# A change to a kernel

A Trainium2 kernel in raw Bass. Each change is traced through the code before it is run; then its result is given, and at the end why.

## The inputs

From the reference program:

~~~python
kernel_name = 'mk_xattn_ffn_d2_seqx_r4_66c015'
~~~

The reference program's inputs, by name, type and shape:

~~~text
x: float32 [2, 1024, 256]
ctx_768: float32 [2, 77, 192]
mask_BxS_bf1: bool [2, 1024]
mask_BxS2_bf1: bool [2, 77]
L0_xattn_Wq: float32 [256, 256]
L0_xattn_bq: float32 [256]
L0_xattn_Wkv: float32 [512, 192]
L0_xattn_bkv: float32 [512]
L0_xattn_Wo: float32 [256, 256]
L0_xattn_bo: float32 [256]
L0_ffn_Wg: float32 [8, 256]
L0_ffn_W1: float32 [8, 1024, 256]
L0_ffn_b1: float32 [8, 1024]
L0_ffn_Wo: float32 [256, 512]
L0_ffn_bo: float32 [256]
L1_xattn_Wq: float32 [256, 128]
L1_xattn_Wk: float32 [192, 128]
L1_xattn_Wv: float32 [192, 256]
L1_xattn_W_film_in: float32 [256, 512]
L1_xattn_b_film_in: float32 [512]
L1_xattn_W_film_out: float32 [256, 512]
L1_xattn_b_film_out: float32 [512]
L1_xattn_g_norm_in: float32 [256]
L1_xattn_b_norm_in: float32 [256]
L1_xattn_g_norm_out: float32 [256]
L1_xattn_b_norm_out: float32 [256]
L1_xattn_g_ffn: float32 [256]
L1_xattn_b_ffn: float32 [256]
L1_xattn_W1: float32 [256, 1024]
L1_xattn_b1: float32 [1024]
L1_xattn_W2: float32 [1024, 256]
L1_xattn_b2: float32 [256]
L1_xattn_log_dt: float32 [256]
L1_xattn_A_re: float32 [256, 64]
L1_xattn_A_im: float32 [256, 64]
L1_xattn_C_re: float32 [256, 64]
L1_xattn_C_im: float32 [256, 64]
L1_xattn_D_skip: float32 [256]
L1_xattn_mod_gate: float32 []
L1_ffn_w_gate: float32 [256, 8]
L1_ffn_w_expert: float32 [256, 256]
L1_ffn_b_expert: float32 [256]
~~~

## The kernel

This version passes the check below. Parts that the changes do not touch are left out, as marked.

~~~python
import math
from contextlib import ExitStack
import concourse.bass as bass
from concourse import mybir
P = 128
NB, L, D = 2, 1024, 256
NT, TB = NB * L // P, L // P
KD = D // P
BLK = 512
NBLK = NB * L // BLK
S2, DC = 77, 192
CC = DC // 2
H0, DH0 = 16, 16
HG = 8
GW = HG * S2
BW = GW // 2
NCH = 5
NE, HID0 = 8, 512
H1, DH1, TOPK = 4, 32, 32
SW = H1 * S2
NS = 64
R = 32
HID1 = 1024
CAP = 100.0
BIAS_ROW = 96
NSEL = 2
ST = (NSEL * NB * L + NE * (P - 1)) // P
FLOOR = -0.5 + 1.0 / 512
KCH, KPARTS = 4, 9
KW = 32
ARENA = 37360
BROWS = 2 * 32 + NE
HUGE = 1.0e30
TAKEN = -3.0e38
ROUND = 1.5 * 2.0 ** 23
EPS = 1e-5
# ... lines 37 to 40 left out
ALU = mybir.AluOpType
ACT = mybir.ActivationFunctionType
AX = mybir.AxisListType.X
ENGINES = ("sync", "scalar", "vector", "gpsimd", "tensor")
class Steps:
    def __init__(self, eng, sem):
        self.eng, self.sem, self.n = eng, sem, 0
    def done(self, ins):
        self.n += 1
        ins.then_inc(self.sem, 1)
    def settle(self):
        self.eng.wait_ge(self.sem, self.n)
def build(nc, d, out, last="F"):
    ctx = ExitStack()
    with ctx:
        def sb(name, shape, dt=F32):
            return ctx.enter_context(nc.sbuf_tensor(name, shape, dt))
        def sem(name):
            return ctx.enter_context(nc.semaphore(name))
        stages = "ABCDEF"[:"ABCDEF".index(last) + 1]
        ps = ctx.enter_context(nc.psum_tensor("ps", [P, 8, BLK], F32))
        X = sb("X", [P, NT, D])
        ident = sb("ident", [P, P])
# ... lines 64 to 69 left out
        sgn = sb("sgn", [P, 1])
# ... lines 71 to 85 left out
        mv = sb("mv", [P, 2 * TB, 2])
        rstd = sb("rstd", [P, 2 * TB])
        arena = sb("arena", [P, ARENA])
        class Region:
            def __init__(self, at=0):
                self.at = at
            def take(self, *dims):
                n = math.prod(dims)
                v = arena[:, self.at:self.at + n]
                self.at += n
                assert self.at <= ARENA, self.at
                names = "abcd"[:len(dims)]
                if len(dims) > 1:
                    kw = {c: k for c, k in zip(names, dims)}
                    v = v.rearrange(f"p ({' '.join(names)}) -> p {' '.join(names)}", **kw)
                return v
# ... lines 102 to 117 left out
        KT = rb.take(R, NS)
# ... lines 119 to 139 left out
        KS0r, KS0i, KSCr, KSCi = (rk.take(4, D) for _ in range(4))
        KS0n, KSCn = rk.take(D), rk.take(D)
        DF = rk.take(4, L)
# ... lines 143 to 147 left out
        rc = Region(keep_k)
        U, XIN = rc.take(NT, D), rc.take(NT, D)
        AT, VW = rc.take(NT * P), rc.take(NB, 2, 2 * D)
        keep_c = rc.at
        uT = rc.take(KD, L)
        wqk = rc.take(KD, NB, SW)
        kb1 = rc.take(NB, SW)
        vT1 = rc.take(KD, NB * S2)
        k1T = rc.take(NB * S2)
        maskb = rc.take(NB, SW)
        tmask = rc.take(NT)
        Sc, Rk, Ex = rc.take(2, SW), rc.take(2, SW), rc.take(2, SW)
        top = rc.take(2, H1, TOPK)
        smC = rc.take(2, 3, H1)
        a77 = rc.take(2, S2)
        xn = rc.take(2, D)
        KL = rc.take(L // P, D)
        rd = Region(keep_c)
        DI = rd.take(8, BLK)
        YF = rd.take(4, 4, D)
# ... lines 168 to 178 left out
        scr_z = nc.dram_tensor("scr_z", [NT * P, D], F32, kind="Internal").ap()
        scr_y = nc.dram_tensor("scr_y", [ST * P, D], F32, kind="Internal").ap()
        scr_k = nc.dram_tensor("scr_k", [L, D], F32, kind="Internal").ap()
        names = """x_in consts_in wA_in wB_in wC_in wE_in rows_in kparam_in dft_in
# ... lines 183 to 190 left out
            exC_in exC attn_ready AT_ps AT_sb film_ps xin_ready maskC vw_zero bfilm_in
# ... lines 192 to 197 left out
        def load(eng, dst, src, signal):
            eng.dma_start(dst, src).then_inc(s[signal], 16)
        def prow(name):
            return d[name].rearrange("(o d) -> o d", o=1).broadcast_to([P, D])
        def chunked(name, k):
            return d[name].rearrange("(k p) n -> p k n", k=k)
        block = ctx.enter_context(nc.Block())
        ends = {e: 0 for e in ENGINES}
        def stage_end(name, eng):
            ends[name] += 1
            eng.drain().then_inc(s["stage_end"], 1)
            eng.wait_ge(s["stage_end"], len(ENGINES) * ends[name])
        def ln_stats(v, own, src, n, at, signal, bs=0):
            for j in range(n):
                own.done(v.bn_stats(bstat[:, bs + j, :], src(j)))
            own.settle()
            for j in range(n):
                ins = v.bn_aggr(mv[:, at + j, :], bstat[:, bs + j, :])
            ins.then_inc(s[signal], 1)
        def ln_rstd(p, own, n, at, stats, count, signal):
            p.wait_ge(s[stats], count)
            own.done(p.tensor_scalar(rstd[:, at:at + n], mv[:, at:at + n, 1], EPS, None, ALU.add))
            own.settle()
            p.tensor_tensor(rstd[:, at:at + n], rstd[:, at:at + n], neghalf[:, 0:n], ALU.pow).then_inc(s[signal], 1)
        def normalise(v, dst, src, k):
            return v.tensor_scalar(dst, src, mv[:, k, 0:1], rstd[:, k:k + 1], ALU.subtract, ALU.mult)
        def chan(i, c):
            v = kp[:, i, :].rearrange("p (j c) -> p j c", j=2)[:, :, c * 16:(c + 1) * 16]
            return v.unsqueeze(3).broadcast_to([P, 2, 16, R])
        def bank(i, n=BLK):
            return ps[:, i, 0:n]
# ... lines 229 to 311 left out
        def _(pe):
            def mm(o, l, r, first, final):
                return pe.matmul(o, l, r, start=first, stop=final)
# ... lines 315 to 332 left out
            for b in range(NB):
# ... lines 334 to 352 left out
                NU = 2 * TB
# ... lines 354 to 410 left out
                def turn_x(u):
                    pe.wait_ge(s[f"gx{u % 2}"], 16 * (u // 2 + 1))
                    if u:
                        pe.wait_ge(s["xTg_sb"], u)
                    for k in range(KD):
                        ins = pe.transpose(ps[:, 6, k * P:(k + 1) * P],
                                           xg[:, u % 2, k * P:(k + 1) * P], ident[:])
                    ins.then_inc(s["xTg_ps"], 1)
# ... lines 419 to 466 left out
            if "C" in stages:
# ... lines 468 to 488 left out
                for b in range(NB):
                    for t in range(TB):
                        n = b * TB + t
                        pe.wait_ge(s["u_ready"], n + 1)
                        if n >= 2:
                            pe.wait_ge(s["uT_sb"], n - 1)
                        for k in range(KD):
                            ins = pe.transpose(ps[:, n % 2, k * P:(k + 1) * P], U[:, n, k * P:(k + 1) * P], ident[:])
                        ins.then_inc(s["uT_ps"], 1)
                    for step in range(TB + 1):
                        if step < TB:
                            n, t = b * TB + step, step
                            pe.wait_ge(s["uT_sb"], n + 1)
                            if n >= 2:
                                pe.wait_ge(s["sC_read"], n - 1)
                            for k in range(KD):
                                ins = mm(bank(2 + n % 2, SW), uT[:, k, t * P:(t + 1) * P], wqk[:, k, b, :], k == 0, k == KD - 1)
                            ins.then_inc(s["sC_ps"], 1)
                        if step >= 1:
                            n = b * TB + step - 1
                            pe.wait_ge(s["attn_ready"], n + 1)
                            if n:
                                pe.wait_ge(s["AT_sb"], n)
                            pe.transpose(ps[0:S2, 4, 0:P], a77[:, n % 2, :], ident[:]).then_inc(s["AT_ps"], 1)
                            pe.wait_ge(s["AT_sb"], n + 1)
                            if n >= 2:
                                pe.wait_ge(s["xin_ready"], n - 1)
                            mm(bank(6 + n % 2), AT[0:BIAS_ROW + 1, n * P:(n + 1) * P], VW[0:BIAS_ROW + 1, b, 0, :], True, True)\
                                .then_inc(s["film_ps"], 1)
                            if b == 0:
                                m = step - 1
                                if m == 0:
                                    pe.wait_ge(s["k_in"], 16)
                                    pe.wait_ge(s["dft_in"], 16)
                                else:
                                    pe.wait_ge(s["ks_done"], m)
                                for k in range(4):
                                    ins = mm(bank(5), DF[:, k, m * P:(m + 1) * P],
                                             KL.rearrange("p (j k) n -> p j k n", j=2)[:, :, k, :], k == 0, k == 3)
                                ins.then_inc(s["ks_ps"], 1)
# ... lines 529 to 560 left out
                def turn_E(i):
                    for t in range(4):
                        n = i * 4 + t
                        pe.wait_ge(s["zE_ready"], n + 1)
                        if n >= 2:
                            pe.wait_ge(s["xTE_sb"], n - 1)
                        for k in range(KD):
                            ins = pe.transpose(ps[:, n % 2, k * P:(k + 1) * P], xnE[:, t, k * P:(k + 1) * P], ident[:])
                        ins.then_inc(s["xTE_ps"], 1)
# ... lines 570 to 617 left out
        def _(a):
            own = Steps(a, s["own_a"])
            def copy(o, i):
                return a.activation(o, i, ACT.Copy)
# ... lines 622 to 633 left out
            for b in range(NB):
# ... lines 635 to 645 left out
                NU = 2 * TB
# ... lines 647 to 661 left out
            if "B" in stages:
# ... lines 663 to 675 left out
                own.done(a.activation(kp[:, 11, :], kp[:, 9, :], ACT.Sin, scale=-two_pi, bias=halfpi[:]))
                a.activation(kp[:, 12, :], kp[:, 7, :], ACT.Sin, scale=math.pi).then_inc(s["kp_exp"], 1)
                a.wait_ge(s["lgB_exp0"], 1)
                a.activation(rt[1], rt[0], ACT.Exp).then_inc(s["lgB_exp"], 1)
                def put_x(u):
                    a.wait_ge(s["xTg_ps"], u + 1)
                    if u >= 2:
                        a.wait_ge(s["h_ps"], u - 1)
                    copy(xTg[:, u % 2, :, :].rearrange("p k c -> p (k c)"), ps[:, 6, 0:D])\
                        .then_inc(s["xTg_sb"], 1)
                put_x(0)
                for st in range(ST + 2):
# ... lines 688 to 695 left out
                    if 0 <= st - 1 < ST:
                        u = st - 1
                        a.wait_ge(s["gT_ps"], u + 1)
                        if u >= 2:
                            a.wait_ge(s["yB_ps"], u - 1)
                        copy(gT[:, u % 2, :, :].rearrange("p f c -> p (f c)"), bank(4)).then_inc(s["gT_sb"], 1)
                    c, part = st // KPARTS, st % KPARTS
                    if 1 <= c <= KCH and part < 2:
# ... lines 704 to 713 left out
                    if c < KCH and part == 3:
                        a.wait_ge(s["kv_arg"], 2 * c + 2)
                        for mag in (Pr, Qr):
                            a.activation(mag, mag, ACT.Exp).then_inc(s["mag_ready"], 1)
                stage_end("scalar", a)
            if "C" in stages:
                a.wait_ge(s["prepC_ps"], 1)
                copy(k1T[:, :], bank(0, NB * S2)).then_inc(s["prepC_sb"], 1)
                for g in range(2):
                    a.wait_ge(s["prepC_ps"], 2 + g)
                    copy(vT1[:, g, :], bank(1 + g, NB * S2)).then_inc(s["prepC_sb"], 1)
                for b in range(NB):
                    for g in range(2):
                        a.wait_ge(s["prepC_ps"], 4 + 2 * b + g)
                        copy(wqk[:, g, b, :], bank(4 + 2 * b + g, SW)).then_inc(s["prepC_sb"], 1)
                for b in range(NB):
                    for t in range(TB):
                        n = b * TB + t
                        a.wait_ge(s["uT_ps"], n + 1)
                        if b and t == 0:
                            a.wait_ge(s["sC_ps"], TB)
                        copy(uT[:, :, t * P:(t + 1) * P], ps[:, n % 2, 0:D].rearrange("p (k c) -> p k c", k=KD))\
                            .then_inc(s["uT_sb"], 1)
                    for t in range(TB):
                        n = b * TB + t
                        a.wait_ge(s["exC_in"], n + 1)
                        a.activation(Ex[:, n % 2, :], Ex[:, n % 2, :], ACT.Exp).then_inc(s["exC"], 1)
                        a.wait_ge(s["AT_ps"], n + 1)
                        if n == 0:
                            a.wait_ge(s["maskC"], 1)
                        copy(AT[0:S2, n * P:(n + 1) * P], ps[0:S2, 4, 0:P]).then_inc(s["AT_sb"], 1)
                        if b == 0:
                            a.wait_ge(s["ks_ps"], t + 1)
                            copy((KS0r, KS0i)[t // 4][:, t % 4, :], ps[:, 5, 0:D]).then_inc(s["ks_sb"], 1)
                stage_end("scalar", a)
            if "D" in stages:
                for n in range(NB * 4):
                    a.wait_ge(s["xf_ps"], n + 1)
                    if n:
                        a.wait_ge(s["yf_ready"], n)
                    copy(XS, ps[:, 0:4, 0:D]).then_inc(s["xf_sb"], 1)
                stage_end("scalar", a)
            if "E" in stages:
                def put_xT(i):
                    for t in range(4):
                        a.wait_ge(s["xTE_ps"], i * 4 + t + 1)
                        if t == 0 and i:
                            a.wait_ge(s["hE_ps"], 8 * i)
                        copy(xT[:, :, t * P:(t + 1) * P], ps[:, t % 2, 0:D].rearrange("p (k c) -> p k c", k=KD))\
                            .then_inc(s["xTE_sb"], 1)
                def put_zTF(i):
                    for t in range(4):
                        a.wait_ge(s["zTF_ps"], i * 4 + t + 1)
                        if t == 0 and i:
                            a.wait_ge(s["yF_ps"], 4 * i)
                        copy(zTF[:, :, t * P:(t + 1) * P], ps[:, 6, 0:D].rearrange("p (k c) -> p k c", k=KD))\
                            .then_inc(s["zTF_sb"], 1)
                put_xT(0)
                for i in range(NBLK):
                    for f in range(HID1 // P):
# ... lines 774 to 777 left out
                        if f == 0 and i:
                            a.wait_ge(s["oE_ps"], 4 * i)
                        a.activation(hT[:, f, :], bank(2 + n % 2), ACT.Gelu, bias=b1p[:, f:f + 1]).then_inc(s["hE_sb"], 1)
                    if i + 1 < NBLK:
                        put_xT(i + 1)
                    if i and "F" in stages:
                        put_zTF(i - 1)
            if "F" in stages:
                put_zTF(NBLK - 1)
                a.wait_ge(s["lgF"], 1)
                a.activation(fs[:, 1], fs[:, 0], ACT.Exp).then_inc(s["lgF_exp"], 1)
        @block.gpsimd
        def _(p):
            own = Steps(p, s["own_p"])
            def add_oE(n):
                p.wait_ge(s["oE_ready"], n + 1)
                p.wait_ge(s["xbE"], n + 1)
                p.tensor_tensor(X[:, n, :], X[:, n, :], oE[:, n % 2, :], ALU.add).then_inc(s["xE_done"], 1)
# ... lines 796 to 800 left out
            for b in range(NB):
                ln_rstd(p, own, TB, 0, "lnA_stats", b + 1, "lnA_rstd")
                p.wait_ge(s["zA_ready"], (b + 1) * TB)
                for t in range(TB):
                    T = b * TB + t
# ... lines 806 to 841 left out
            if "C" in stages:
                own.done(p.memset(AT[:, :], 0.0))
                own.settle()
                p.memset(AT[BIAS_ROW:BIAS_ROW + 1, :], 1.0).then_inc(s["maskC"], 1)
                p.wait_ge(s["maskC"], 1)
                for b in range(NB):
                    ln_rstd(p, own, TB, 0, "lnC_stats", b + 1, "lnC_rstd")
                    ln_rstd(p, own, TB, TB, "lnU_stats", b + 1, "lnU_rstd")
                stage_end("gpsimd", p)
            if "D" in stages:
                for b in range(NB):
                    for m in range(4):
# ... lines 854 to 857 left out
                        kn = KS0n if m == 0 else KS0r[:, m, :]
                        p.tensor_tensor(pt_[:, 0, :], XS[:, 2, :], KS0r[:, m, :], ALU.mult).then_inc(s["pr_p"], 1)
                        p.tensor_tensor(pt_[:, 1, :], XS[:, 3, :], KS0i[:, m, :], ALU.mult).then_inc(s["pr_p"], 1)
                        p.tensor_tensor(pt_[:, 2, :], XS[:, 2, :], KS0i[:, m, :], ALU.mult).then_inc(s["pr_p"], 1)
                        p.tensor_tensor(pt_[:, 3, :], XS[:, 3, :], kn, ALU.mult).then_inc(s["pr_p"], 1)
                    p.wait_ge(s["xf_ps"], 4 * b + 4)
                    for t in range(TB):
                        T = b * TB + t
                        p.tensor_tensor(XIN[:, T, :], XIN[:, T, :], rows[:, DSKIP, :], ALU.mult).then_inc(s["xskip"], 1)
                stage_end("gpsimd", p)
            if "E" in stages:
# ... lines 869 to 886 left out
        def _(v):
            own = Steps(v, s["own_v"])
            def tt(o, x, y, op):
                own.done(v.tensor_tensor(o, x, y, op))
            def ts(o, x, c1, c2, op0, op1=ALU.bypass):
                own.done(v.tensor_scalar(o, x, c1, c2, op0, op1) if c2 is not None else v.tensor_scalar(o, x, c1, None, op0))
            def stt(o, x, c, y, op0, op1):
                return v.scalar_tensor_tensor(out=o, in0=x, scalar=c, in1=y, op0=op0, op1=op1)
            def bc(x, n):
                return x.unsqueeze(2).broadcast_to([x.shape[0], x.shape[1], n])
            def earlier_tiles(a, b, totals):
                own.done(v.memset(a, 0.0))
                own.settle()
                own.done(v.tensor_copy(a[:, 1:NT, :], totals[:, 0:NT - 1, :]))
                own.settle()
                shift = 1
                while shift < NT:
                    own.done(v.tensor_copy(b[:, 0:shift, :], a[:, 0:shift, :]))
                    tt(b[:, shift:NT, :], a[:, shift:NT, :], a[:, 0:NT - shift, :], ALU.add)
                    own.settle()
                    a, b, shift = b, a, 2 * shift
                return a
# ... lines 909 to 917 left out
            for b in range(NB):
# ... lines 919 to 924 left out
                NU = 2 * TB
                for step in range(NU + 4):
# ... lines 927 to 943 left out
                    if step >= 4 and step % 2 == 1:
                        T = b * TB + (step - 5) // 2
# ... lines 946 to 949 left out
            if "B" in stages:
# ... lines 951 to 970 left out
                ARE, AIM, CRE, CIM, LOGDT, DT, AR, TURN, TH, ABS, SIN, COS, SINH = range(13)
                q = lambda i: kp[:, i, :]
                def op(o, x, y, kind):
                    tt(q(o), q(x), q(y), kind)
                    own.settle()
                def turns(o, r, x):
                    ts(r, x, ROUND, -ROUND, ALU.add, ALU.add)
                    own.settle()
                    tt(o, x, r, ALU.subtract)
                    own.settle()
# ... lines 981 to 1025 left out
                def red(o, x, kind):
                    own.done(v.tensor_reduce(o, x, AX, kind))
                    own.settle()
                def tts(o, x, y, kind):
                    tt(o, x, y, kind)
                    own.settle()
                def recip(o, x):
                    own.done(v.reciprocal(o, x))
                    own.settle()
# ... lines 1035 to 1107 left out
                def turns4(o, r):
                    ts(r, o, ROUND, -ROUND, ALU.add, ALU.add)
                    own.settle()
                    tt(o, o, r, ALU.subtract)
                    own.settle()
                    return stt(r, o, -1.0, o, ALU.mult, ALU.max)
                def quads(x):
                    return x.rearrange("p (j c k) -> p j c k", j=2, k=R)
                def flat(x):
                    return x.rearrange("p c k -> p (c k)")
# ... lines 1118 to 1158 left out
                for T in range(NT):
                    v.wait_ge(s[f"gy{T % 2}"], 32 * (T // 2 + 1))
                    own.done(stt(X[:, T, :], yg[:, T % 2, 0, :], cw[:, 0, T:T + 1], X[:, T, :], ALU.mult, ALU.add))
                    own.settle()
                    stt(X[:, T, :], yg[:, T % 2, 1, :], cw[:, 1, T:T + 1], X[:, T, :], ALU.mult, ALU.add).then_inc(s["xB_done"], 1)
                stage_end("vector", v)
            if "C" in stages:
                v.wait_ge(s["wC_in"], 16 * 6)
                v.memset(VW[:], 0.0).then_inc(s["vw_zero"], 1)
                for b in range(NB):
                    ts(maskb[:, b, :].rearrange("p (h k) -> p h k", h=H1),
# ... lines 1170 to 1172 left out
                for b in range(NB):
                    v.tensor_tensor(kb1[:, b, :].rearrange("p (h k) -> p h k", h=H1),
                                    k1T[:, b * S2:(b + 1) * S2].unsqueeze(1).broadcast_to([P, H1, S2]),
                                    bc(mask32[:], S2), ALU.mult).then_inc(s["prepC_v"], 1)
                v.wait_ge(s["bfilm_in"], 16 * NB)
                for b in range(NB):
                    for io in range(2):
# ... lines 1180 to 1195 left out
                for b in range(NB):
                    ln_stats(v, own, lambda j: X[:, b * TB + j, :], TB, 0, "lnC_stats")
                    v.wait_ge(s["lnC_rstd"], b + 1)
                    for t in range(TB):
                        normalise(v, U[:, b * TB + t, :], X[:, b * TB + t, :], t).then_inc(s["u_ready"], 1)
                    v.wait_ge(s["u_ready"], (b + 1) * TB)
                    ln_stats(v, own, lambda j: U[:, b * TB + j, :], TB, TB, "lnU_stats")
                    v.wait_ge(s["lnU_rstd"], b + 1)
                    for step in range(TB + 1):
                        if step < TB:
                            n, par = b * TB + step, step % 2
                            S, Rr, E = Sc[:, par, :], Rk[:, par, :], Ex[:, par, :]
                            hv = lambda x: x.rearrange("p (h k) -> p h k", h=H1)
                            v.wait_ge(s["sC_ps"], n + 1)
                            stt(S, bank(2 + n % 2, SW), 1.0 / math.sqrt(DH1), maskb[:, b, :], ALU.mult, ALU.add)\
                                .then_inc(s["sC_read"], 1)
                            v.wait_ge(s["sC_read"], n + 1)
                            for r in range(TOPK // 8):
                                cur = S if r == 0 else Rr
                                for h in range(H1):
                                    own.done(v.max(top[:, par, h, 8 * r:8 * r + 8], hv(cur)[:, h, :]))
                                own.settle()
                                if r == 0:
                                    v.tensor_tensor(hv(E), hv(S), bc(top[:, par, :, 0], S2), ALU.subtract)\
                                        .then_inc(s["exC_in"], 1)
                                for h in range(H1):
                                    own.done(v.match_replace(hv(Rr)[:, h, :], top[:, par, h, 8 * r:8 * r + 8],
                                                             hv(cur)[:, h, :], TAKEN))
                                own.settle()
                            v.wait_ge(s["exC"], n + 1)
                            own.done(stt(E, Rr, TAKEN / 1.5, E, ALU.is_le, ALU.mult))
                            own.settle()
                            own.done(v.tensor_reduce(smC[:, par, 0, :], hv(E), AX, ALU.add))
                            own.settle()
                            own.done(v.reciprocal(smC[:, par, 1, :], smC[:, par, 0, :]))
                            own.settle()
                            ts(smC[:, par, 2, :], smC[:, par, 1, :], tmask[:, n:n + 1], None, ALU.mult)
                            own.settle()
                            tt(hv(E), hv(E), bc(smC[:, par, 2, :], S2), ALU.mult)
                            own.settle()
                            if n >= 2:
                                v.wait_ge(s["AT_ps"], n - 1)
                            v.tensor_reduce(a77[:, par, :], E.rearrange("p (h k) -> p k h", h=H1), AX, ALU.add)\
                                .then_inc(s["attn_ready"], 1)
                        if step >= 1:
                            n = b * TB + step - 1
                            par = n % 2
                            if b == 0:
                                m = step - 1
                                v.wait_ge(s["ks_sb"], m + 1)
                                stt((KSCr, KSCi)[m // 4][:, m % 4, :], (KS0r, KS0i)[m // 4][:, m % 4, :], sgn[:, 0:1],
                                    ps[:, 5, D:2 * D], ALU.mult, ALU.add).then_inc(s["ks_done"], 1)
                            own.done(normalise(v, xn[:, par, :], U[:, n, :], TB + step - 1))
                            own.settle()
                            v.wait_ge(s["film_ps"], n + 1)
                            tt(xn[:, par, :], xn[:, par, :], ps[:, 6 + n % 2, 0:D], ALU.mult)
                            own.settle()
                            v.tensor_tensor(XIN[:, n, :], xn[:, par, :], ps[:, 6 + n % 2, D:2 * D], ALU.add)\
                                .then_inc(s["xin_ready"], 1)
# ... lines 1255 to 1261 left out
            if "D" in stages:
                for b in range(NB):
                    for m in range(4):
# ... lines 1265 to 1268 left out
                        Y, T = (lambda r: YF[:, m, r, :]), (lambda r: tmpD[:, r, :])
# ... lines 1270 to 1283 left out
                    for t in range(TB):
                        n = b * TB + t
                        T = tmpD[:, 4 + n % 2, :]
# ... lines 1287 to 1296 left out
            if "E" in stages:
                v.wait_ge(s["b1p_ps"], 1)
                v.tensor_tensor(b1p, ps[:, 7, 0:HID1 // P], b1[:], ALU.add).then_inc(s["b1p_sb"], 1)
                ts(w1[:, 0, :], w1[:, 0, :], gb_ffn[:, 0, 0:1], None, ALU.mult)
                v.tensor_scalar(w1[:, 1, :], w1[:, 1, :], gb_ffn[:, 0, 1:2], None, ALU.mult).then_inc(s["w1s"], 1)
                def front_E(i):
                    ln_stats(v, own, lambda j: U[:, 4 * i + j, :], 4, 0, "lnE_stats")
                    v.wait_ge(s["lnE_rstd"], i + 1)
                    if i:
                        v.wait_ge(s["xTE_ps"], 4 * i)
                    for t in range(4):
                        normalise(v, xnE[:, t, :], U[:, 4 * i + t, :], t).then_inc(s["zE_ready"], 1)
                    for t in range(4):
                        own.done(v.tensor_tensor(U[:, 4 * i + t, :], U[:, 4 * i + t, :], rows[:, B2, :], ALU.add))
                    own.settle()
                def add_E(n):
                    v.wait_ge(s["oE_ps"], n + 1)
                    v.tensor_tensor(U[:, n, :], U[:, n, :], ps[:, 4 + n % 2, 0:D], ALU.add).then_inc(s["oE_read"], 1)
                    v.wait_ge(s["oE_read"], n + 1)
                    ln_stats(v, own, lambda j: U[:, n, :], 1, 8 + n % 2, "lnO_stats", bs=TB + n % 2)
                def norm_E(n):
                    v.wait_ge(s["lnO_rstd"], n + 1)
                    if n >= 2:
                        v.wait_ge(s["xE_done"], n - 1)
                    own.done(normalise(v, oE[:, n % 2, :], U[:, n, :], 8 + n % 2))
                    own.settle()
                    v.tensor_tensor(oE[:, n % 2, :], oE[:, n % 2, :], rows[:, GNO, :], ALU.mult).then_inc(s["oE_ready"], 1)
                def front_F(i):
                    v.wait_ge(s["xE_done"], 4 * i + 4)
                    ln_stats(v, own, lambda j: X[:, 4 * i + j, :], 4, 4, "lnF_stats", bs=4)
                    v.wait_ge(s["lnF_rstd"], i + 1)
                    if i:
                        v.wait_ge(s["zTF_ps"], 4 * i)
                    for t in range(4):
                        normalise(v, zF[:, t, :], X[:, 4 * i + t, :], 4 + t).then_inc(s["zF_ready"], 1)
                def back_F(i):
                    for t in range(4):
                        n = 4 * i + t
                        v.wait_ge(s["yF_ps"], n + 1)
                        tt(yF[:, n, :], ps[:, 7, 0:D], rows[:, BEXP, :], ALU.add)
                        v.tensor_copy(lg[:, n, :], ps[:, 7, D:D + NE]).then_inc(s["yF_sb"], 1)
# ... lines 1338 to 1381 left out
def host_inputs(inp):
    import numpy as np
    A = {k: np.ascontiguousarray(np.asarray(x)) for k, x in inp.items()}
# ... lines 1385 to 1392 left out
    o["c_desc8"] = np.tile(np.arange(NE, 0, -1, dtype=np.float32), (P, 4))
    o["c_ramps"] = np.tile(np.concatenate([R * np.arange(R), np.arange(R)]).astype(np.float32), (P, 1))
    N = L
# ... lines 1396 to 1406 left out
    def columns(*v):
        return np.concatenate([x.reshape(-1, P) for x in v]).T
# ... lines 1409 to 1415 left out
    o["c_iota"] = np.tile(np.arange(P, dtype=np.float32), (P, 1))
# ... lines 1417 to 1432 left out
def kernel(**inputs):
    import concourse.bacc as bacc
    from concourse.bass_utils import run_bass_kernel_spmd
    nc = bacc.Bacc("TRN2", target_bir_lowering=False, num_devices=1)
    arrays = host_inputs(inputs)
    d = {k: nc.dram_tensor(f"in_{k}", a.shape, mybir.dt.from_np(a.dtype), kind="ExternalInput").ap()
         for k, a in arrays.items()}
    out = nc.dram_tensor("out", (NB, L, D), F32, kind="ExternalOutput").ap()
    build(nc, d, out)
    r = run_bass_kernel_spmd(nc, [{f"in_{k}": a for k, a in arrays.items()}], core_ids=[0])
    return r.results[0]["out"]
~~~

## The check

Each version is built for the chip and then run in the instruction-level simulator with its race detector on. The run must end, and the outputs must be finite and agree with the reference within bounds. A version can fail by a data race, a semaphore race, a deadlock, NaN or inf, wrong values, a read of memory that it has not written, or a refusal by the build. The simulator fills memory that was never written with NaN and refuses most reads of bytes that still belong to an earlier tile.

## Change 1, to the kernel above

~~~diff
--- before.py
+++ after.py
@@ -28,7 +28,7 @@
 FLOOR = -0.5 + 1.0 / 512
 KCH, KPARTS = 4, 9
 KW = 32
-ARENA = 37360
+ARENA = 37328
 BROWS = 2 * 32 + NE
 HUGE = 1.0e30
 TAKEN = -3.0e38
@@ -83,8 +83,8 @@
         mgate = sb("mgate", [P, 1])
         tmask8, vmask8 = sb("tmask8", [P, NT], U8), sb("vmask8", [P, NB, S2], U8)
         bstat = sb("bstat", [P, TB + 2, 6])
-        mv = sb("mv", [P, 2 * TB, 2])
-        rstd = sb("rstd", [P, 2 * TB])
+        mv = sb("mv", [P, 3 * TB, 2])
+        rstd = sb("rstd", [P, 3 * TB])
         arena = sb("arena", [P, ARENA])
         class Region:
             def __init__(self, at=0):
@@ -149,17 +149,17 @@
         U, XIN = rc.take(NT, D), rc.take(NT, D)
         AT, VW = rc.take(NT * P), rc.take(NB, 2, 2 * D)
         keep_c = rc.at
-        uT = rc.take(KD, L)
+        uT = rc.take(2, KD, P)
         wqk = rc.take(KD, NB, SW)
+        filmS = Region(rc.at).take(2, 2 * D)
         kb1 = rc.take(NB, SW)
         vT1 = rc.take(KD, NB * S2)
         k1T = rc.take(NB * S2)
         maskb = rc.take(NB, SW)
         tmask = rc.take(NT)
         Sc, Rk, Ex = rc.take(2, SW), rc.take(2, SW), rc.take(2, SW)
-        top = rc.take(2, H1, TOPK)
-        smC = rc.take(2, 3, H1)
-        a77 = rc.take(2, S2)
+        top, topx = rc.take(2, H1, TOPK), rc.take(2, H1, TOPK)
+        smC = rc.take(2, 4, H1)
         xn = rc.take(2, D)
         KL = rc.take(L // P, D)
         rd = Region(keep_c)
@@ -188,7 +188,7 @@
             gx0 gx1 xTg_ps xTg_sb h_ps sig_ready g_ready gT_ps gT_sb yB_ps yB_ready ys0 ys1 gy0 gy1 xB_done
             kp_exp kp_par kv_arg mag_ready k_trig k_sin k_used k_ps k_sb k_out k_in w2_in wfilm_in ks_ps ks_sb ks_done
             lnC_stats lnC_rstd u_ready uT_ps uT_sb lnU_stats lnU_rstd prepC_ps prepC_sb prepC_v sC_ps sC_read
-            exC_in exC attn_ready AT_ps AT_sb film_ps xin_ready maskC vw_zero bfilm_in
+            top_neg top_full exC ex_sum rec_ready weighted xn_ready film_sb attn_ready AT_ps AT_sb film_ps xin_ready maskC vw_zero bfilm_in
             dfi_in xf_ps xf_sb xf_read pr_p pr_v yf_ready yd_ps xskip xt_ready
             lnE_stats lnE_rstd zE_ready xTE_ps xTE_sb b1p_ps b1p_sb w1s hE_ps hE_sb oE_ps oE_read
             lnO_stats lnO_rstd oE_ready xbE xE_done
@@ -486,46 +486,52 @@
                             ins = mm(ps[0:S2, 2 * b + io, :], vT1[:, g, b * S2:(b + 1) * S2], wfilm[:, g, io, :], g == 0, g == 1)
                         ins.then_inc(s["prepC_ps"], 1)
                 pe.wait_ge(s["prepC_v"], 6)
-                for b in range(NB):
-                    for t in range(TB):
-                        n = b * TB + t
-                        pe.wait_ge(s["u_ready"], n + 1)
+                def turn_u(n):
+                    pe.wait_ge(s["u_ready"], n + 1)
+                    if n >= 2:
+                        pe.wait_ge(s["uT_sb"], n - 1)
+                    for k in range(KD):
+                        ins = pe.transpose(ps[:, n % 2, k * P:(k + 1) * P], U[:, n, k * P:(k + 1) * P], ident[:])
+                    ins.then_inc(s["uT_ps"], 1)
+                def scores(n):
+                    pe.wait_ge(s["uT_sb"], n + 1)
+                    if n >= 2:
+                        pe.wait_ge(s["sC_read"], n - 1)
+                    for k in range(KD):
+                        ins = mm(bank(2 + n % 2, SW), uT[:, n % 2, k, :], wqk[:, k, n // TB, :], k == 0, k == KD - 1)
+                    ins.then_inc(s["sC_ps"], 1)
+                turn_u(0)
+                turn_u(1)
+                scores(0)
+                for step in range(NT + 1):
+                    if step + 2 < NT:
+                        turn_u(step + 2)
+                    if step + 1 < NT:
+                        scores(step + 1)
+                    if 1 <= step <= 8:
+                        m = step - 1
+                        if m == 0:
+                            pe.wait_ge(s["k_in"], 16)
+                            pe.wait_ge(s["dft_in"], 16)
+                        else:
+                            pe.wait_ge(s["ks_done"], m)
+                        for k in range(4):
+                            ins = mm(bank(5), DF[:, k, m * P:(m + 1) * P],
+                                     KL.rearrange("p (j k) n -> p j k n", j=2)[:, :, k, :], k == 0, k == 3)
+                        ins.then_inc(s["ks_ps"], 1)
+                    if step >= 1:
+                        n = step - 1
+                        pe.wait_ge(s["attn_ready"], n + 1)
+                        if n:
+                            pe.wait_ge(s["AT_sb"], n)
+                        for h in range(H1):
+                            ins = mm(ps[0:S2, 4, 0:P], Ex[:, n % 2, h * S2:(h + 1) * S2], ident[:], h == 0, h == H1 - 1)
+                        ins.then_inc(s["AT_ps"], 1)
+                        pe.wait_ge(s["AT_sb"], n + 1)
                         if n >= 2:
-                            pe.wait_ge(s["uT_sb"], n - 1)
-                        for k in range(KD):
-                            ins = pe.transpose(ps[:, n % 2, k * P:(k + 1) * P], U[:, n, k * P:(k + 1) * P], ident[:])
-                        ins.then_inc(s["uT_ps"], 1)
-                    for step in range(TB + 1):
-                        if step < TB:
-                            n, t = b * TB + step, step
-                            pe.wait_ge(s["uT_sb"], n + 1)
-                            if n >= 2:
-                                pe.wait_ge(s["sC_read"], n - 1)
-                            for k in range(KD):
-                                ins = mm(bank(2 + n % 2, SW), uT[:, k, t * P:(t + 1) * P], wqk[:, k, b, :], k == 0, k == KD - 1)
-                            ins.then_inc(s["sC_ps"], 1)
-                        if step >= 1:
-                            n = b * TB + step - 1
-                            pe.wait_ge(s["attn_ready"], n + 1)
-                            if n:
-                                pe.wait_ge(s["AT_sb"], n)
-                            pe.transpose(ps[0:S2, 4, 0:P], a77[:, n % 2, :], ident[:]).then_inc(s["AT_ps"], 1)
-                            pe.wait_ge(s["AT_sb"], n + 1)
-                            if n >= 2:
-                                pe.wait_ge(s["xin_ready"], n - 1)
-                            mm(bank(6 + n % 2), AT[0:BIAS_ROW + 1, n * P:(n + 1) * P], VW[0:BIAS_ROW + 1, b, 0, :], True, True)\
-                                .then_inc(s["film_ps"], 1)
-                            if b == 0:
-                                m = step - 1
-                                if m == 0:
-                                    pe.wait_ge(s["k_in"], 16)
-                                    pe.wait_ge(s["dft_in"], 16)
-                                else:
-                                    pe.wait_ge(s["ks_done"], m)
-                                for k in range(4):
-                                    ins = mm(bank(5), DF[:, k, m * P:(m + 1) * P],
-                                             KL.rearrange("p (j k) n -> p j k n", j=2)[:, :, k, :], k == 0, k == 3)
-                                ins.then_inc(s["ks_ps"], 1)
+                            pe.wait_ge(s["film_sb"], n - 1)
+                        mm(bank(6 + n % 2), AT[0:BIAS_ROW + 1, n * P:(n + 1) * P], VW[0:BIAS_ROW + 1, n // TB, 0, :], True, True)\
+                            .then_inc(s["film_ps"], 1)
                 stage_end("tensor", pe)
             if "D" in stages:
                 for b in range(NB):
@@ -726,25 +732,42 @@
                     for g in range(2):
                         a.wait_ge(s["prepC_ps"], 4 + 2 * b + g)
                         copy(wqk[:, g, b, :], bank(4 + 2 * b + g, SW)).then_inc(s["prepC_sb"], 1)
-                for b in range(NB):
-                    for t in range(TB):
-                        n = b * TB + t
-                        a.wait_ge(s["uT_ps"], n + 1)
-                        if b and t == 0:
-                            a.wait_ge(s["sC_ps"], TB)
-                        copy(uT[:, :, t * P:(t + 1) * P], ps[:, n % 2, 0:D].rearrange("p (k c) -> p k c", k=KD))\
-                            .then_inc(s["uT_sb"], 1)
-                    for t in range(TB):
-                        n = b * TB + t
-                        a.wait_ge(s["exC_in"], n + 1)
-                        a.activation(Ex[:, n % 2, :], Ex[:, n % 2, :], ACT.Exp).then_inc(s["exC"], 1)
-                        a.wait_ge(s["AT_ps"], n + 1)
-                        if n == 0:
-                            a.wait_ge(s["maskC"], 1)
-                        copy(AT[0:S2, n * P:(n + 1) * P], ps[0:S2, 4, 0:P]).then_inc(s["AT_sb"], 1)
-                        if b == 0:
-                            a.wait_ge(s["ks_ps"], t + 1)
-                            copy((KS0r, KS0i)[t // 4][:, t % 4, :], ps[:, 5, 0:D]).then_inc(s["ks_sb"], 1)
+                def put_uT(n):
+                    a.wait_ge(s["uT_ps"], n + 1)
+                    if n >= 2:
+                        a.wait_ge(s["sC_ps"], n - 1)
+                    copy(uT[:, n % 2, :, :].rearrange("p k c -> p (k c)"), ps[:, n % 2, 0:D]).then_inc(s["uT_sb"], 1)
+                put_uT(0)
+                put_uT(1)
+                for n in range(NT + 1):
+                    if n < NT:
+                        a.wait_ge(s["top_neg"], n + 1)
+                        if n >= 2:
+                            a.wait_ge(s["AT_ps"], n - 1)
+                        for h in range(H1):
+                            a.activation(Ex[:, n % 2, h * S2:(h + 1) * S2], Sc[:, n % 2, h * S2:(h + 1) * S2], ACT.Exp,
+                                         bias=smC[:, n % 2, 3, h:h + 1]).then_inc(s["exC"], 1)
+                        if n + 2 < NT:
+                            put_uT(n + 2)
+                        a.wait_ge(s["top_full"], n + 1)
+                        if n >= 2:
+                            a.wait_ge(s["ex_sum"], 4 * (n - 1))
+                        for h in range(H1):
+                            a.activation(topx[:, n % 2, h, :], top[:, n % 2, h, :], ACT.Exp, bias=smC[:, n % 2, 3, h:h + 1],
+                                         accum_out=smC[:, n % 2, 0, h:h + 1]).then_inc(s["ex_sum"], 1)
+                    if n:
+                        T = n - 1
+                        if T < TB:
+                            a.wait_ge(s["ks_ps"], T + 1)
+                            copy((KS0r, KS0i)[T // 4][:, T % 4, :], ps[:, 5, 0:D]).then_inc(s["ks_sb"], 1)
+                        a.wait_ge(s["AT_ps"], T + 1)
+                        if T == 0:
+                            a.wait_ge(s["maskC"], 2)
+                        copy(AT[0:S2, T * P:(T + 1) * P], ps[0:S2, 4, 0:P]).then_inc(s["AT_sb"], 1)
+                        a.wait_ge(s["film_ps"], T + 1)
+                        if T >= 2:
+                            a.wait_ge(s["xin_ready"], T - 1)
+                        copy(filmS[:, T % 2, :], bank(6 + T % 2)).then_inc(s["film_sb"], 1)
                 stage_end("scalar", a)
             if "D" in stages:
                 for n in range(NB * 4):
@@ -840,13 +863,36 @@
                             .then_inc(s[f"gy{T % 2}"], 16)
                 stage_end("gpsimd", p)
             if "C" in stages:
-                own.done(p.memset(AT[:, :], 0.0))
-                own.settle()
+                p.memset(AT[:, :], 0.0).then_inc(s["maskC"], 1)
+                p.wait_ge(s["maskC"], 1)
                 p.memset(AT[BIAS_ROW:BIAS_ROW + 1, :], 1.0).then_inc(s["maskC"], 1)
-                p.wait_ge(s["maskC"], 1)
-                for b in range(NB):
+                p.wait_ge(s["maskC"], 2)
+                def rstd_u(b):
                     ln_rstd(p, own, TB, 0, "lnC_stats", b + 1, "lnC_rstd")
-                    ln_rstd(p, own, TB, TB, "lnU_stats", b + 1, "lnU_rstd")
+                    ln_rstd(p, own, TB, TB * (b + 1), "lnU_stats", b + 1, "lnU_rstd")
+                rstd_u(0)
+                for step in range(1, NT + 2):
+                    if step >= 2:
+                        n = step - 2
+                        p.wait_ge(s["film_sb"], n + 1)
+                        p.wait_ge(s["xn_ready"], n + 1)
+                        own.done(p.tensor_tensor(xn[:, n % 2, :], xn[:, n % 2, :], filmS[:, n % 2, 0:D], ALU.mult))
+                        own.settle()
+                        p.tensor_tensor(XIN[:, n, :], xn[:, n % 2, :], filmS[:, n % 2, D:2 * D], ALU.add)\
+                            .then_inc(s["xin_ready"], 1)
+                    if step == 3:
+                        rstd_u(1)
+                    if step <= NT:
+                        n = step - 1
+                        hE = Ex[:, n % 2, :].rearrange("p (h k) -> p h k", h=H1)
+                        p.wait_ge(s["rec_ready"], n + 1)
+                        p.wait_ge(s["exC"], 4 * (n + 1))
+                        p.tensor_tensor(hE, hE, smC[:, n % 2, 2, :].unsqueeze(2).broadcast_to([P, H1, S2]), ALU.mult)\
+                            .then_inc(s["weighted"], 1)
+                        if n >= 2:
+                            p.wait_ge(s["xin_ready"], n - 1)
+                        p.tensor_scalar(xn[:, n % 2, :], U[:, n, :], mv[:, TB + n, 0:1], rstd[:, TB + n:TB + n + 1],
+                                        ALU.subtract, ALU.mult).then_inc(s["xn_ready"], 1)
                 stage_end("gpsimd", p)
             if "D" in stages:
                 for b in range(NB):
@@ -1193,65 +1239,63 @@
                             tt(sc, sc, rows[r97, GNI, :], ALU.mult)
                             own.settle()
                         v.nop().then_inc(s["prepC_v"], 1)
-                for b in range(NB):
+                def front_u(b):
                     ln_stats(v, own, lambda j: X[:, b * TB + j, :], TB, 0, "lnC_stats")
                     v.wait_ge(s["lnC_rstd"], b + 1)
                     for t in range(TB):
                         normalise(v, U[:, b * TB + t, :], X[:, b * TB + t, :], t).then_inc(s["u_ready"], 1)
                     v.wait_ge(s["u_ready"], (b + 1) * TB)
-                    ln_stats(v, own, lambda j: U[:, b * TB + j, :], TB, TB, "lnU_stats")
-                    v.wait_ge(s["lnU_rstd"], b + 1)
-                    for step in range(TB + 1):
-                        if step < TB:
-                            n, par = b * TB + step, step % 2
-                            S, Rr, E = Sc[:, par, :], Rk[:, par, :], Ex[:, par, :]
-                            hv = lambda x: x.rearrange("p (h k) -> p h k", h=H1)
-                            v.wait_ge(s["sC_ps"], n + 1)
-                            stt(S, bank(2 + n % 2, SW), 1.0 / math.sqrt(DH1), maskb[:, b, :], ALU.mult, ALU.add)\
-                                .then_inc(s["sC_read"], 1)
-                            v.wait_ge(s["sC_read"], n + 1)
-                            for r in range(TOPK // 8):
-                                cur = S if r == 0 else Rr
-                                for h in range(H1):
-                                    own.done(v.max(top[:, par, h, 8 * r:8 * r + 8], hv(cur)[:, h, :]))
-                                own.settle()
-                                if r == 0:
-                                    v.tensor_tensor(hv(E), hv(S), bc(top[:, par, :, 0], S2), ALU.subtract)\
-                                        .then_inc(s["exC_in"], 1)
-                                for h in range(H1):
-                                    own.done(v.match_replace(hv(Rr)[:, h, :], top[:, par, h, 8 * r:8 * r + 8],
-                                                             hv(cur)[:, h, :], TAKEN))
-                                own.settle()
-                            v.wait_ge(s["exC"], n + 1)
-                            own.done(stt(E, Rr, TAKEN / 1.5, E, ALU.is_le, ALU.mult))
+                    ln_stats(v, own, lambda j: U[:, b * TB + j, :], TB, TB * (b + 1), "lnU_stats")
+                    v.wait_ge(s["lnU_stats"], b + 1)
+                hv = lambda x: x.rearrange("p (h k) -> p h k", h=H1)
+                front_u(0)
+                for step in range(NT + 1):
+                    if step == 3:
+                        front_u(1)
+                    n, par = step, step % 2
+                    S, Rr = Sc[:, par, :], Rk[:, par, :]
+                    if n < NT:
+                        v.wait_ge(s["sC_ps"], n + 1)
+                        if n >= 2:
+                            v.wait_ge(s["exC"], 4 * (n - 1))
+                        stt(S, bank(2 + n % 2, SW), 1.0 / math.sqrt(DH1), maskb[:, n // TB, :], ALU.mult, ALU.add)\
+                            .then_inc(s["sC_read"], 1)
+                        v.wait_ge(s["sC_read"], n + 1)
+                    for r in range(TOPK // 8):
+                        if n < NT:
+                            cur = S if r == 0 else Rr
+                            for h in range(H1):
+                                ins = v.max(top[:, par, h, 8 * r:8 * r + 8], hv(cur)[:, h, :])
+                                if r == 3 and h == H1 - 1:
+                                    ins.then_inc(s["top_full"], 1)
+                                    v.wait_ge(s["top_full"], n + 1)
+                                else:
+                                    own.done(ins)
                             own.settle()
-                            own.done(v.tensor_reduce(smC[:, par, 0, :], hv(E), AX, ALU.add))
+                            if r == 0:
+                                v.tensor_scalar(smC[:, par, 3, :], top[:, par, :, 0], -1.0, None, ALU.mult)\
+                                    .then_inc(s["top_neg"], 1)
+                            for h in range(H1):
+                                own.done(v.match_replace(hv(Rr)[:, h, :], top[:, par, h, 8 * r:8 * r + 8],
+                                                         hv(cur)[:, h, :], TAKEN))
                             own.settle()
-                            own.done(v.reciprocal(smC[:, par, 1, :], smC[:, par, 0, :]))
+                        if r == 0 and n:
+                            q_ = smC[:, 1 - par]
+                            v.wait_ge(s["ex_sum"], 4 * n)
+                            own.done(v.reciprocal(q_[:, 1, :], q_[:, 0, :]))
                             own.settle()
-                            ts(smC[:, par, 2, :], smC[:, par, 1, :], tmask[:, n:n + 1], None, ALU.mult)
-                            own.settle()
-                            tt(hv(E), hv(E), bc(smC[:, par, 2, :], S2), ALU.mult)
-                            own.settle()
-                            if n >= 2:
-                                v.wait_ge(s["AT_ps"], n - 1)
-                            v.tensor_reduce(a77[:, par, :], E.rearrange("p (h k) -> p k h", h=H1), AX, ALU.add)\
-                                .then_inc(s["attn_ready"], 1)
-                        if step >= 1:
-                            n = b * TB + step - 1
-                            par = n % 2
-                            if b == 0:
-                                m = step - 1
-                                v.wait_ge(s["ks_sb"], m + 1)
-                                stt((KSCr, KSCi)[m // 4][:, m % 4, :], (KS0r, KS0i)[m // 4][:, m % 4, :], sgn[:, 0:1],
-                                    ps[:, 5, D:2 * D], ALU.mult, ALU.add).then_inc(s["ks_done"], 1)
-                            own.done(normalise(v, xn[:, par, :], U[:, n, :], TB + step - 1))
-                            own.settle()
-                            v.wait_ge(s["film_ps"], n + 1)
-                            tt(xn[:, par, :], xn[:, par, :], ps[:, 6 + n % 2, 0:D], ALU.mult)
-                            own.settle()
-                            v.tensor_tensor(XIN[:, n, :], xn[:, par, :], ps[:, 6 + n % 2, D:2 * D], ALU.add)\
-                                .then_inc(s["xin_ready"], 1)
+                            v.tensor_scalar(q_[:, 2, :], q_[:, 1, :], tmask[:, n - 1:n], None, ALU.mult)\
+                                .then_inc(s["rec_ready"], 1)
+                    if n:
+                        E = Ex[:, 1 - par, :]
+                        v.wait_ge(s["weighted"], n)
+                        stt(E, Rk[:, 1 - par, :], TAKEN / 1.5, E, ALU.is_le, ALU.mult).then_inc(s["attn_ready"], 1)
+                    if 1 <= step <= 8:
+                        m = step - 1
+                        v.wait_ge(s["ks_sb"], m + 1)
+                        stt((KSCr, KSCi)[m // 4][:, m % 4, :], (KS0r, KS0i)[m // 4][:, m % 4, :], sgn[:, 0:1],
+                            ps[:, 5, D:2 * D], ALU.mult, ALU.add).then_inc(s["ks_done"], 1)
+                v.wait_ge(s["ks_done"], 8)
                 for re, im, ny in ((KS0r, KS0i, KS0n), (KSCr, KSCi, KSCn)):
                     own.done(v.tensor_copy(ny, re[:, 0, :]))
                     own.settle()
~~~

### Trace

1. The hunks in order.
- `ARENA` drops by 32 floats. `mv` and `rstd` grow to 24 slots (+16 and +8 floats).
- Arena: `uT` becomes (2, KD, P). `filmS` aliases from `kb1` onward. `topx` is new, `smC` gets 4 rows, `a77` goes.
- Semaphores: `exC_in` goes. `top_neg`, `top_full`, `ex_sum`, `rec_ready`, `weighted`, `xn_ready` and `film_sb` come.
- PE: one pipeline over 16 tiles. Banks 0/1 hold transposes, 2/3 scores, 4 AT, 5 ks, 6/7 film. AT is now four accumulating matmuls.
- ACT: `put_uT`, per-head Exp, a summed Exp of `top`, copies of ks, AT and film.
- Pool: `rstd_u`, weighting of `Ex`, `xn`, `XIN`.
- Vector: `front_u`, top-k, reciprocal, masking, ks combination.

2. Space. `uT` falls from 2048 to 512 floats, `top`/`topx` add 256, `smC` adds 8 and `a77` frees 154, so `rc` shrinks by 1426. The other tensors grow by 24 while the arena gives back 32. Which region sets the maximum is in left-out lines, so the assert cannot be summed. The `rc` side is smaller.

3. Does `filmS` hit live data? It spans 1024 floats: `kb1` 616, `vT1` 308, then 100 of the 154 in `k1T`. `maskb` begins at 1078, so it is untouched. PE reads `kb1` and `vT1` in the prep. Vector reads `k1T` before its `prepC_v` increments, and PE waits for `prepC_v` 6. The first write is ACT's copy after `film_ps` 1, which PE issues after all of that. The matmuls complete in order, so the alias is closed.

4. Banks 0/1 and `uT`. `turn_u(2)` waits `uT_sb` 1, so bank 0 has been copied. `put_uT(2)` waits `sC_ps` 1, so `scores(0)` has read slot 0. `turn_u(15)` waits `uT_sb` 14, tile 13, the previous user of bank 1. `scores(n)` waits `sC_read` n-1, which frees bank 2+n%2.

5. Banks 4 to 7. AT matmuls for n wait `AT_sb` n. Each computes `Ex` slice transposed times identity, started at h 0 and summed over four heads: shape 77 by 128, the old reduce plus transpose. Bank 5: ACT reads the first half and signals `ks_sb`, Vector waits for it before reading the second, and PE waits `ks_done` m. No two engines meet there. Film n waits `film_sb` n-1, the copy of tile n-2. ACT's copy T waits `xin_ready` T-1, so Pool has finished `filmS` slot T%2.

6. Could the mid-loop `front_u(1)` deadlock? Vector at step 3 waits `lnC_rstd` 2. Pool reaches `rstd_u(1)` at step 3 after `film_sb` 2. That needs ACT iteration 2, T=1: `ks_ps` 2, `AT_ps` 2, `film_ps` 2. Those need `ks_done` 1 and `attn_ready` 2, from Vector steps 1 and 2. `attn_ready` 2 needs `weighted` 2, Pool step 2, which needs `film_sb` 1 and `rec_ready` 2. Vector gives `rec_ready` 2 at step 2 after `ex_sum` 8 from ACT iteration 1. Every supplier comes before step 3. Tile 8's `u_ready` 9 is first wanted by `turn_u(8)` at PE step 6, after `front_u(1)`. At the end, Vector step 16 waits `ex_sum` 64 and `weighted` 16, and Pool step 17 waits `film_sb` 16; ACT's iteration 16 supplies it. No cycle.

7. Softmax buffers. `Sc` slot: Vector waits `exC` 4(n-1), so tile n-2 was read. `top` slot: the previous Vector step waited `ex_sum` 4(n-1), covering tile n-2. `smC` row 0 is rewritten by ACT after `top_full` n+1, which follows the settled reciprocal of tile n-2. Row 2 was read by Pool before `weighted`, which Vector has waited on. `Ex` is rewritten after `AT_ps` n-1. Summing exp over the 32 `top` values gives the same denominator as summing the selected entries. These closures all name a wait.

8. `maskC` now goes to 2: the whole memset, then the bias row. ACT waits 2 before its first `AT` write, and PE reads `AT` after `AT_sb`. Operands: Pool touches only SBUF. The film product comes through `filmS`, written by ACT, which may read PSUM. The Exp bias is a `[P,1]` pointer, which ScalarE takes.

9. `mv` and `bstat`. `lnU` for b=0 fills slots 8 to 15 and for b=1 slots 16 to 23, matching `mv[:, TB + n]` for n 0 to 15. `bstat` is reused after a wait on `lnC_rstd` or on `lnU_stats`. `mv` is written by Vector, and Pool waits `lnU_stats` inside `ln_rstd` before any `xn`.

10. Who orders `rstd[:, TB + n]`? The writer is Pool's own last instruction in `ln_rstd`: `p.tensor_tensor(rstd..., ALU.pow).then_inc(s[signal], 1)`, signalling `lnU_rstd`. The removed Vector line `v.wait_ge(s["lnU_rstd"], b + 1)` was the wait on it. In the new printed code nothing waits on `lnU_rstd`. The added Vector wait names `lnU_stats`, and the new reader is on Pool.

11. Pool's first trip: `rstd_u(0)` ends with the pow over `rstd[:, 8:16]`. Its previous `own.settle()` covers only the EPS add. At step 1 Pool waits `rec_ready` 1 and `exC` 4, issues the weighting, then issues `p.tensor_scalar(xn..., rstd[:, TB + n:TB + n + 1], ...)` with n=0. Could `rec_ready` 1 carry the pow's completion indirectly? Its chain is `ex_sum` 4, `top_full` 1, `sC_ps` 1, `uT_sb`, `u_ready`, `lnC_rstd` 1. The last is the earlier pow, over slots 0 to 7. `exC` has the same ancestry. Nothing in the chain follows the `lnU` pow. The weighting in between is not waited on by Pool before the read.

12. Does Pool's program order suffice? The GPSIMD Engine Reference of the Trainium skill says completion gates whatever waits on an instruction's semaphore and does not hold back the next Pool instruction. Its measured stale case is across cores, and here each core reads its own 16 partitions, so silicon might give the right value. That page does not state that program order makes the same-core read safe. The kernel's own dependent Pool pairs are all separated by a wait: EPS add and pow by `own.settle()`, the two memsets by `maskC`, `xn` by `xn_ready`. This pair alone has none. Timing would probably let the pow finish long before, so the values need not be wrong, but the write and read have no ordering increment.

13. Later trips: tile 1 at step 2 reads slot 9. Before it, `weighted` 1 has been waited on by Vector and leads to `film_sb` 1, so the pow is behind a later Pool completion. For b=1 the pow at step 3 is read by tile 8 at step 9, after several `own.settle()` waits. The exposed read is tile 0.

14. Remaining places: `xn` is rewritten after `xin_ready` n-1. `KS0r` and `KSCr` are final by `ks_done` 8 before Vector copies `ny`. The `KL` load is in left-out lines.

15. Weighing: banks, slots and progress hold. The one uncovered dependence is the `lnU` pow into `rstd` followed by Pool's tile 0 `xn` read, whose only wait was removed. It is present on every schedule as an unordered pair, so a race report is the expected first failure. The remaining doubt is whether same-core Pool order is accepted.

Verdict before the run: it fails with a data race (chance of passing: 24 in 100).

### Result

The version failed with a data race.

~~~text
RaceCondition: Single-core race (core 0)
READ(rstd) without proper synchronization with prior op WRITE(rstd) which is Pool instruction #149, but this READ is only synchronized with Pool instructions through #148.
Prior Instruction I-6653 :  PL TensorTensor wait:S[own_p]>=9 out=[dt.float32@rstd_set+8:[[24, 128], [1, 8]]] in=[dt.float32@rstd_set+8:[[24, 128], [1, 8]], dt.float32@neghalf_set:[[8, 128], [1, 8]]] op=AluOpType.pow  update:S[lnU_rstd]++1
Current Instruction I-6657 :  PL TensorScalarPtr out=[dt.float32@arena_set+26838:[[37328, 128], [1, 256]]] in=[dt.float32@arena_set+8704:[[37328, 128], [1, 256]], dt.float32@mv_set+16:[[48, 128], [1, 1]], dt.float32@rstd_set+8:[[24, 128], [1, 1]]] op0=AluOpType.subtract reverse0=False op1=AluOpType.mult reverse1=False apply_transpose=False is_tensor_scalar_addr=False is_scalar_tensor_tensor=False is_tensor_tensor_scan=False negate_second_output=False  update:S[xn_ready]++1
~~~

## Trying a fix

Steps 10 and 11 found this. I-6653, Pool #149, is the `pow` over `rstd_set+8` signalling `lnU_rstd`. I-6657 is tile 0's `xn` read, synchronized only through #148, the EPS add behind `own_p>=9`. A repair must wait on `lnU_rstd` before that read.

~~~diff
--- before.py
+++ after.py
@@ -871,4 +871,5 @@
                     ln_rstd(p, own, TB, 0, "lnC_stats", b + 1, "lnC_rstd")
                     ln_rstd(p, own, TB, TB * (b + 1), "lnU_stats", b + 1, "lnU_rstd")
+                    p.wait_ge(s["lnU_rstd"], b + 1)
                 rstd_u(0)
                 for step in range(1, NT + 2):
~~~

Each `rstd_u` call now ends only after its own `pow` has completed, so both halves of `rstd` are final before Pool reads them. The counts 1 and 2 come from Pool instructions already issued, so no cycle or space cost appears. The remaining risk is a fault that this early stop hid, in the softmax values, the bank handovers or left-out lines; the recounted waits there hold, which favours passing. Chance of passing: 84 in 100.

The patched version passed the check.

The pass confirms that a Pool wait on `lnU_rstd` closes the reported pair and that no second fault was hidden behind it in the simulator; the patched version was not run on a chip. It cures the fault. It also holds the weighting of tile 0 behind the `pow`, which the reported pair does not need. A single wait just before the first `xn` read should be enough, since by step 13 the second batch is already ordered; that form was not run. The text before the run says that a repair must wait on `lnU_rstd`, which is too strict: a Pool wait on a later Pool completion, such as `weighted` 1, placed before the read would order the pair too.

## Why change 1 failed

The rule that decides the case is the one in the GPSIMD page: completion gates what waits on the semaphore, not the next Pool instruction. The checker applies it even to one engine's own write and read.

In the passing kernel the reader was Vector, behind `v.wait_ge(s["lnU_rstd"], b + 1)`. The change moved the read to Pool and dropped that wait.

For the chip the case is unclear. Both operands start at the same partition, so each core reads its own write, while the page's measured staleness is across cores, and a weighting instruction lies between.

The trace in hindsight. The forecast before the first run was right, by the real cause. Steps 10 and 11 decided the case and hold. Recounted: arena saving 1426, `filmS` 1024 over 616 + 308 + 100, final `ex_sum` 64, and tile 0 reading slot 8. The result settles step 12's doubt for the checker: Pool program order is not accepted, even within one core. It leaves the chip open, and step 12's remark that timing would probably let the pow finish was a guess. Steps 2 and 14 rested on left-out lines; the patched version passed with the same space and `KL` code, which supports both, as it does the progress argument of step 6.

To carry over. When a read moves to the engine that produces the value and the old reader's wait is deleted, check that the new reader still waits for the completion of the write, by its own increment or by one that is ordered after it, or stands behind an explicit drain of that engine issued after the write. Trace each wait before the read back to see whether it comes after that write or only after an earlier one.
